# A change to a kernel

A Trainium2 kernel in raw Bass. Each change is traced through the code before it is run; then its result is given, and at the end why.

## The inputs

From the reference program:

~~~python
kernel_name = 'mk_gnn_resnorm_d2_gnn_r8_f3c02a'
~~~

The reference program's inputs, by name, type and shape:

~~~text
x: float32 [1250, 768]
src: int32 [40000]
dst: int32 [40000]
edge_type_3: int32 [40000]
node_type_3: int32 [1250]
L0_gnn_W_fc: float32 [64, 64]
L0_gnn_attn_l: float32 [12, 64]
L0_gnn_attn_r: float32 [12, 64]
L0_gnn_W_res: float32 [64, 64]
L1_gnn_node_emb: float32 [3, 128]
L1_gnn_w_rel1: float32 [3, 896, 896]
L1_gnn_w_root1: float32 [896, 896]
L1_gnn_b1: float32 [896]
L1_gnn_w_rel2: float32 [3, 896, 768]
L1_gnn_w_root2: float32 [896, 768]
L1_gnn_b2: float32 [768]
L1_gnn_w_rel3: float32 [3, 768, 768]
L1_gnn_w_root3: float32 [768, 768]
L1_gnn_b3: float32 [768]
~~~

## The kernel

This version passes the check below. Parts that the changes do not touch are left out, as marked.

~~~python
from contextlib import ExitStack
import concourse.bass as bass
from concourse import mybir
ALU = mybir.AluOpType
ACT = mybir.ActivationFunctionType
AX = mybir.AxisListType
F32 = mybir.dt.float32
F32R = mybir.dt.float32r
BF16 = mybir.dt.bfloat16
FP16 = mybir.dt.float16
I32 = mybir.dt.int32
U16 = mybir.dt.uint16
N = 1250
T = 125
NT = N // T
E = 40000
CH = 125
NCH = E // CH
CG = 4
REM_B = 16
NRUN = NCH // CG
EQ = 4
EJ = NCH // EQ
R = 3
WD = 25
NW = N // WD
WT = T // WD
KEY = R * WD
BANK = NT // 2
MAGIC = 12582912.0
EXACT = 4096.0
H = 12
HD = 64
D = H * HD
KX = D // 128
D1 = D + 128
SLOPE = 0.2
EPS = 1e-5
NOEDGE = 1e30
CAP = 1e10
ROWS = [(0, 418), (418, 416), (834, 416)]
def count_matrices(nc, io, dram, csum, nbr, score_cols, ident):
    with ExitStack() as ctx:
        sb = lambda name, shape, dt: ctx.enter_context(nc.sbuf_tensor(name, shape, dt))
        ps = lambda name, shape, dt: ctx.enter_context(nc.psum_tensor(name, shape, dt))
        sem = lambda name: ctx.enter_context(nc.semaphore(name))
# ... lines 47 to 80 left out
        rows = sb("score_rows", [2 * H, T], F32)
# ... lines 82 to 93 left out
        half = sem("csum_half"); summed = sem("summed"); turned_c = sem("turned_c"); tp_free = sem("tp_free")
        magic = sem("magic"); csum_kept = sem("csum_kept")
        w_in = sem("w_in"); cleared = sem("cleared"); small_turned = sem("small_turned")
# ... lines 97 to 99 left out
        def tile_staged(eng, tt, b):
            eng.wait_ge(evac[0], (tt * WT + (3, WT)[b]) * 2)
            eng.wait_ge(evac[1], (tt * WT + (2, WT)[b]) * 2)
        def run_range(eng, w):
            return (eng.value_load(tab[0:1, 0, bass.ds(w, 1)], min_val=0, max_val=NRUN - 1),
                    eng.value_load(tab[0:1, 1, bass.ds(w, 1)], min_val=1, max_val=NRUN))
# ... lines 106 to 151 left out
        def _(pool):
            nc.gpsimd.memset(u[:], 0.0).then_inc(cleared, 1)
            nc.gpsimd.memset(wresT[:], 0.0).then_inc(cleared, 1)
            nc.gpsimd.iota(iota_rem[:], [[1, T], [0, REM_B]], channel_multiplier=0, allow_small_or_imprecise_dtypes=True).then_inc(consts, 1)
            nc.gpsimd.iota(iota_key[:], [[R * N, NT], [N, R], [1, WD]], channel_multiplier=0, allow_small_or_imprecise_dtypes=True).then_inc(consts, 1)
            nc.gpsimd.iota(minus_w[:], [[-WD, NW]], channel_multiplier=0, allow_small_or_imprecise_dtypes=True).then_inc(consts, 1)
            nc.gpsimd.iota(num[:, 0], [[1, NRUN]], base=1, channel_multiplier=0, allow_small_or_imprecise_dtypes=True).then_inc(consts, 1)
            nc.gpsimd.iota(num[:, 1], [[-1, NRUN]], base=NRUN, channel_multiplier=0, allow_small_or_imprecise_dtypes=True).then_inc(consts, 1)
            nc.gpsimd.iota(wst[:], [[WD - 1, 2]], channel_multiplier=WD, allow_small_or_imprecise_dtypes=True).then_inc(consts, 1)
            nc.gpsimd.memset(oh_rem[:, T], 1.0).then_inc(consts, 1)
            nc.gpsimd.memset(nob[:], NOEDGE).then_inc(consts, 1)
            nc.gpsimd.memset(zero[:], 0.0).then_inc(consts, 1)
            with pool.Fori(0, NT // 2) as tt:
                for b in range(2):
                    tile_staged(pool, tt, b)
                    g = tt * 2 + b
                    pool.wait_ge(csum_kept, g)
                    pool.wait_ge(turned_c, g)
                    nc.gpsimd.tensor_tensor(csf[:], stage[0:T, b, 0], stage[0:T, b, 1], ALU.add).then_inc(half, 1)
                    pool.wait_ge(half, g + 1)
                    nc.gpsimd.tensor_tensor(csf[:], csf[:], stage[0:T, b, 2], ALU.add).then_inc(summed, 1)
# ... lines 173 to 398 left out
def identity(nc, ident):
    with nc.semaphore("id_zero") as id_zero, nc.semaphore("id_done") as id_done, nc.Block() as block:
        @block.gpsimd
        def _(pool):
            nc.gpsimd.memset(ident[:], 0.0).then_inc(id_zero, 1)
            pool.wait_ge(id_zero, 1)
            nc.gpsimd.affine_select(out=ident[:], in_=ident[:], compare_op=ALU.not_equal, fill=1.0, base=0,
                                    pattern=[[-1, 128]], channel_multiplier=1).then_inc(id_done, 1)
def attention_maxima(nc, io, dram, x, res, nbr, ident):
    with ExitStack() as ctx:
        sb = lambda name, shape, dt: ctx.enter_context(nc.sbuf_tensor(name, shape, dt))
        sem = lambda name: ctx.enter_context(nc.semaphore(name))
# ... lines 411 to 413 left out
        rows = sb("rows_b2", [H, 4, N], F32)
        pm = ctx.enter_context(nc.psum_tensor("pm", [128, 3, 512], F32))
# ... lines 416 to 420 left out
        def _(sp):
            sp.dma_start(rows[:, 0], dram["scores"][1]).then_inc(a2_in, 16)
            for h in range(H):
                if h >= 2:
                    sp.wait_ge(maxed, (h - 1) * NT)
                sp.dma_start(a1[:, h % 2], dram["scores"][0, h:h + 1, :].to_broadcast([T, N])).then_inc(a1_in[h % 2], 16)
                if h == 1:
                    sp.dma_start(x, io["x"].rearrange("(t p) f -> p t f", p=T)).then_inc(x_in, 16)
                    sp.dma_start(res[:], dram["res"].rearrange("(t p) f -> p t f", p=T)).then_inc(x_in, 16)
            sp.wait_ge(x_in, 32)
            sp.wait_ge(dv, 6)
            sp.dma_start(dram["uv"].rearrange("m h n -> h m n"), rows[:, 2:4]).then_inc(uv_out, 16)
            sp.wait_ge(uv_out, 16)
        @block.vector
        def _(dve):
            for h in range(H):
                dve.wait_ge(a1_in[h % 2], (h // 2 + 1) * 16)
                for t in range(NT):
                    if h or t >= 2:
                        dve.wait_ge(maxed, h * NT + t - 1)
                    nc.vector.tensor_tensor_reduce(junk[:, t % 2], a1[:, h % 2], nbr[:, t], 1.0, -3e38,
                                                   ALU.subtract, ALU.max, tops[:, t, h:h + 1]).then_inc(maxed, 1)
            dve.wait_ge(turned, 1)
            for m, k in enumerate((4, 4, 2)):
                nc.vector.tensor_copy(rows[:, 1, m * 4 * T:(m * 4 + k) * T], pm[0:H, m, 0:k * T]).then_inc(dv, 1)
            dve.wait_ge(dv, 3)
            dve.wait_ge(a2_in, 16)
            nc.vector.tensor_tensor(rows[:, 2], rows[:, 0], rows[:, 1], ALU.add).then_inc(dv, 1)
            dve.wait_ge(dv, 4)
            nc.vector.scalar_tensor_tensor(out=rows[:, 1], in0=rows[:, 2], scalar=SLOPE, in1=rows[:, 2],
                                           op0=ALU.mult, op1=ALU.max).then_inc(dv, 1)
            dve.wait_ge(dv, 5)
            nc.vector.tensor_tensor(rows[:, 2], rows[:, 0], rows[:, 1], ALU.subtract)
            nc.vector.scalar_tensor_tensor(out=rows[:, 3], in0=rows[:, 0], scalar=SLOPE, in1=rows[:, 1],
                                           op0=ALU.mult, op1=ALU.subtract).then_inc(dv, 1)
        @block.tensor
        def _(pe):
            pe.wait_ge(maxed, H * NT)
            for t in range(NT):
                ins = nc.tensor.transpose(pm[0:H, t // 4, (t % 4) * T:(t % 4 + 1) * T], tops[:, t, :], ident[0:T, 0:T])
            ins.then_inc(turned, 1)
def attention_sum(nc, io, dram, x, res, score_cols, csum, ident):
    with ExitStack() as ctx:
        sb = lambda name, shape, dt: ctx.enter_context(nc.sbuf_tensor(name, shape, dt))
        ps = lambda name, shape, dt: ctx.enter_context(nc.psum_tensor(name, shape, dt))
        sem = lambda name: ctx.enter_context(nc.semaphore(name))
        uv = sb("uv", [T, 2, 2, N], F32)
        ex = sb("ex", [T, 2, 2, N], F32)
        pw = sb("pw", [T, 2, N], F32)
# ... lines 470 to 477 left out
        w_in = sem("w_in3"); w_clear = sem("w_clear"); w_turned = sem("w_turned"); w_kept = sem("w_kept")
# ... lines 479 to 486 left out
        def _(sp):
            sp.dma_start(wfc[:], io["L0_gnn_W_fc"]).then_inc(w_in, 16)
            with sp.Fori(0, H // 2) as hh:
                for b in range(2):
                    sp.wait_ge(uv_used[b], hh)
                    for m in range(2):
                        sp.dma_start(uv[:, b, m], dram["uv"][m, bass.ds(hh * 2 + b, 1), :].to_broadcast([T, N])
                                     ).then_inc(uv_in[b], 16)
        @block.gpsimd
        def _(pool):
            nc.gpsimd.memset(wfcT[:], 0.0).then_inc(w_clear, 1)
            nc.gpsimd.memset(xh[:], 1.0).then_inc(w_clear, 1)
            pool.wait_ge(w_clear, 2)
            with pool.Fori(0, H // 2) as hh:
                for b in range(2):
                    pool.wait_ge(o_full[b], hh)
                    nc.gpsimd.tensor_copy(xh[:, b, :, 0:HD], x[:, :, bass.ds((hh * 2 + b) * HD, HD)]
                                          ).then_inc(xh_ready[b], 1)
        @block.scalar
        def _(act):
            def keep_sum(hh, b):
                act.wait_ge(o_full[b], hh + 1)
                act.wait_ge(f_full, hh * 2 + b)
                for c, (o, w) in enumerate(ROWS):
                    nc.scalar.copy(oT[:, o:o + w], po[:, b, c, 0:w]).then_inc(o_kept, 1)
            def head(hh, b, before=None):
                act.wait_ge(uv_in[b], hh * 32 + 32)
                for s in range(NT):
                    if s == 2 and before:
                        keep_sum(*before)
                    act.wait_ge(p_ready, (hh * 2 + b) * NT + s - (s > 0 or b > 0))
                    for m in range(2):
                        ins = nc.scalar.activation(ex[:, s % 2, m], uv[:, b, m], ACT.Exp,
                                                   bias=score_cols[:, m, s, bass.ds(hh * 2 + b, 1)])
                        ins.then_inc(e_ready, 1)
                nc.scalar.drain().then_inc(uv_used[b], 1)
            run_heads(act, head, keep_sum)
# ... lines 524 to 559 left out
            def turn(hh, b):
                g = hh * 2 + b
                pe.wait_ge(o_kept, g * 3 + 3)
                pe.wait_ge(f_used, g * NT)
                for t in range(NT):
                    ins = nc.tensor.matmul(pf[:, t // 5, (t % 5) * (HD + 1):(t % 5 + 1) * (HD + 1)],
                                           oT[:, t * T:(t + 1) * T], wfcT[:], start=True, stop=True)
                ins.then_inc(f_full, 1)
# ... lines 568 to 586 left out
def norm_tiles(nc, x, res, dram, name):
    with ExitStack() as ctx:
        sb = lambda n, shape, dt: ctx.enter_context(nc.sbuf_tensor(n + name, shape, dt))
        sem = lambda n: ctx.enter_context(nc.semaphore(n + name))
        st = sb("st", [T, NT, 2, 6], F32)
        mv = sb("mv", [T, NT, 2], F32)
        ve = sb("ve", [T, 3, NT], F32)
        added = sem("ln_added"); stats = sem("ln_stats"); aggr = sem("ln_aggr"); ve_s = sem("ln_ve")
        rooted = sem("ln_rooted"); normed = sem("ln_normed"); out_s = sem("ln_out")
        block = ctx.enter_context(nc.Block())
        @block.vector
        def _(dve):
            for t in range(NT):
                nc.vector.scalar_tensor_tensor(out=x[:, t], in0=res[:, t, 0:D], scalar=0.0, in1=x[:, t],
                                               op0=ALU.max, op1=ALU.add).then_inc(added, 1)
            for t in range(NT):
                dve.wait_ge(added, t + 1)
                for m in range(2):
                    nc.vector.bn_stats(st[:, t, m], x[:, t, m * 384:(m + 1) * 384]).then_inc(stats, 1)
            for t in range(NT):
                dve.wait_ge(stats, 2 * t + 2)
                nc.vector.bn_aggr(mv[:, t], st[:, t]).then_inc(aggr, 1)
            dve.wait_ge(aggr, NT)
            nc.vector.tensor_scalar(ve[:, 0], mv[:, :, 1], EPS, None, ALU.add).then_inc(ve_s, 1)
            dve.wait_ge(rooted, 1)
            nc.vector.reciprocal(ve[:, 2], ve[:, 1]).then_inc(ve_s, 1)
            dve.wait_ge(ve_s, 2)
            for t in range(NT):
                nc.vector.tensor_scalar(x[:, t], x[:, t], mv[:, t, 0:1], ve[:, 2, t:t + 1], ALU.subtract,
                                        ALU.mult).then_inc(normed, 1)
        @block.scalar
        def _(act):
            act.wait_ge(ve_s, 1)
            nc.scalar.activation(ve[:, 1], ve[:, 0], ACT.Sqrt).then_inc(rooted, 1)
        @block.sync
        def _(sp):
            for t in range(NT):
                sp.wait_ge(normed, t + 1)
                sp.dma_start(dram[t * T:(t + 1) * T, :], x[:, t]).then_inc(out_s, 16)
            sp.wait_ge(out_s, 16 * NT)
GP = 2 * T
NG = N // GP
CT_SLOT = [0, 1, 0, 1, 2]
CT_USES = [2, 2, 1]
def node_state(nc, io, dram, h_hi, h_lo, acc, identr, inv, ident):
    with ExitStack() as ctx:
        sb = lambda name, shape, dt: ctx.enter_context(nc.sbuf_tensor(name, shape, dt))
        sem = lambda name: ctx.enter_context(nc.semaphore(name))
        nt = sb("nt", [R, N], I32)
        ntf = sb("ntf", [R, N], F32)
        kind = sb("kind", [R, 1], F32)
        emb = sb("emb", [R, 128], F32)
        part = sb("deg_part", [NT * R, NT, T], F32)
        deg = sb("deg", [NT * R, T], F32)
        pd = ctx.enter_context(nc.psum_tensor("pdeg", [T, 512], F32))
        pe_ = ctx.enter_context(nc.psum_tensor("pemb", [T, 3, 512], F32))
        small_in = sem("small_in"); x_in = [sem(f"x1_in{b}") for b in range(2)]; kinds = sem("kinds")
        dv = sem("dv_c0"); hot = sem("hot"); emb_sum = sem("emb_sum"); emb_in = sem("emb_in"); deg_sum = sem("deg_sum"); deg_turned = sem("deg_turned")
        hi = sem("hi_c0"); lo = sem("lo_c0")
        block = ctx.enter_context(nc.Block())
        @block.sync
        def _(sp):
            sp.dma_start(nt[:], io["node_type_3"].rearrange("(a n) -> a n", a=1).to_broadcast([R, N])).then_inc(small_in, 16)
            sp.dma_start(emb[:], io["L1_gnn_node_emb"]).then_inc(small_in, 16)
            sp.dma_start(part[:], dram["deg"].rearrange("t (r s d) -> (t r) s d", r=R, s=NT)).then_inc(small_in, 16)
            for b in range(2):
                sp.dma_start(acc[:, b * 5:b * 5 + 5, 0:D],
                             dram["x1"][b * 5 * T:(b + 1) * 5 * T, :].rearrange("(t p) f -> p t f", p=T)).then_inc(x_in[b], 16)
        @block.gpsimd
        def _(pool):
            nc.gpsimd.iota(kind[:], [[0, 1]], channel_multiplier=1, allow_small_or_imprecise_dtypes=True).then_inc(kinds, 1)
        @block.tensor
        def _(pe):
            pe.wait_ge(deg_sum, 1)
            nc.tensor.transpose(pd[:, 0:NT * R], deg[:], ident[0:NT * R, 0:NT * R]).then_inc(deg_turned, 1)
            pe.wait_ge(hot, 1)
            for t in range(NT):
                ins = nc.tensor.matmul(pe_[:, t // 4, (t % 4) * 128:(t % 4 + 1) * 128], ntf[:, t * T:(t + 1) * T],
                                       emb[:], start=True, stop=True)
            ins.then_inc(emb_sum, 1)
        @block.vector
        def _(dve):
            dve.wait_ge(small_in, 48)
            dve.wait_ge(kinds, 1)
            nc.vector.tensor_copy(ntf[:], nt[:]).then_inc(dv, 1)
            dve.wait_ge(dv, 1)
            nc.vector.tensor_scalar(ntf[:], ntf[:], kind[:], None, ALU.is_equal).then_inc(hot, 1)
            nc.vector.tensor_reduce(deg[:], part[:].rearrange("q s d -> q d s"), AX.X, ALU.add).then_inc(deg_sum, 1)
            dve.wait_ge(deg_turned, 1)
            nc.vector.tensor_scalar(inv[:], pd[:, 0:NT * R], 1.0, None, ALU.max).then_inc(dv, 1)
            dve.wait_ge(dv, 2)
            nc.vector.reciprocal(inv[:], inv[:]).then_inc(dv, 1)
            for j in range(2):
                nc.vector.tensor_copy(identr[:, j, j * T:(j + 1) * T], ident[0:T, 0:T])
                nc.vector.tensor_scalar(identr[:, j, (1 - j) * T:(2 - j) * T], ident[0:T, 0:T], 0.0, None, ALU.mult)
            dve.wait_ge(emb_sum, 1)
            for m, k in enumerate((4, 4, 2)):
                nc.vector.tensor_copy(acc[:, m * 4:m * 4 + k, D:D1],
                                      pe_[:, m, 0:k * 128].rearrange("p (t f) -> p t f", t=k)).then_inc(emb_in, 1)
            for t in range(NT):
                dve.wait_ge(hi, t + 1)
                nc.vector.tensor_tensor(h_lo[:, t], acc[:, t], h_hi[:, t].bitcast(F32), ALU.subtract).then_inc(lo, 1)
        @block.scalar
        def _(act):
            act.wait_ge(emb_in, 3)
            for t in range(NT):
                act.wait_ge(x_in[t // 5], 16)
                nc.scalar.copy(h_hi[:, t], acc[:, t]).then_inc(hi, 1)
def rgcn_layer(nc, dram, layer, w_root, w_rel, bias, din, dout, last, bufs):
    h_hi, h_lo, acc, w_hi, w_lo, w_raw, g_hi, g_lo, ct, bc, identr, inv = bufs
    KT = din // 128
    S = NG * KT
    half = dout // 2
    with ExitStack() as ctx:
        sem = lambda name: ctx.enter_context(nc.semaphore(f"{name}_{layer}"))
        pa = ctx.enter_context(nc.psum_tensor(f"pa_{layer}", [128, 2, 512], F32))
        pp = ctx.enter_context(nc.psum_tensor(f"pp_{layer}", [T, 2, 2, 512], F32))
        bias_in = sem("bias_in")
        w_in = [sem(f"w_raw_in{b}") for b in range(2)]
        w_hi_done = sem("w_hi_done"); w_lo_done = sem("w_lo_done")
        ct_in = [sem(f"ct_in{b}") for b in range(3)]
        agg_done = sem("agg_done"); hi_done = sem("g_hi_done"); lo_done = sem("g_lo_done")
        prod_done = sem("prod_done"); out_done = sem("out_done")
        h_hi_done = sem("h_hi_done"); h_lo_done = sem("h_lo_done")
        block = ctx.enter_context(nc.Block())
        w_fills = [(KT + 1) // 2, KT // 2]
        @block.sync
        def _(sp):
            sp.dma_start(bc[:, 0:dout], bias.rearrange("(a n) -> a n", a=1).to_broadcast([T, dout])).then_inc(bias_in, 16)
            def load(q, src, k):
                sp.wait_ge(w_lo_done, q * KT + k - (k > 0))
                sp.dma_start(w_raw[:, k % 2, 0:dout], src).then_inc(w_in[k % 2], 16)
            for k in range(KT):
                load(0, w_root[k * 128:(k + 1) * 128, :], k)
            with sp.Fori(0, R) as r:
                for k in range(KT):
                    load(r + 1, w_rel[bass.ds(r, 1), k * 128:(k + 1) * 128, :].rearrange("a p n -> (a p) n"), k)
        @block.gpsimd
        def _(pool):
            with pool.Fori(0, R) as r:
                for g in range(NG):
                    free = (r * NG + (3, 4, NG + 1, NG + 2, NG)[g]) * KT
                    pool.wait_ge(agg_done, free)
                    pool.dma_start(ct[:, CT_SLOT[g]].bitcast(F32),
                                   dram["ct"][bass.ds(r, 1), g].rearrange("a (s p) d -> (a p) s d", p=T)
                                   ).then_inc(ct_in[CT_SLOT[g]], 16)
        @block.tensor
        def _(pe):
            def aggregate(q, n, root, r):
                g, k = divmod(n, KT)
                pe.wait_ge(lo_done, q * S + n - (n > 0))
                if not root and k == 0:
                    slot = CT_SLOT[g]
                    pe.wait_ge(ct_in[slot], (r * CT_USES[slot] + (g // 2 if slot < 2 else 0) + 1) * 16)
                f = slice(k * 128, (k + 1) * 128)
                if root:
                    pairs = [(h[:, 2 * g + j, f], identr[:, j]) for h in (h_hi, h_lo) for j in range(2)]
                else:
                    pairs = [(h[:, s, f], ct[:, CT_SLOT[g], s]) for s in range(NT) for h in (h_hi, h_lo)]
                for i, (a, b) in enumerate(pairs):
                    ins = nc.tensor.matmul(pa[:, n % 2, 0:GP], a, b, start=i == 0, stop=i == len(pairs) - 1)
                ins.then_inc(agg_done, 1)
            def product(q, n):
                g, k = divmod(n, KT)
                pe.wait_ge(lo_done, q * S + n + 1)
                if g == 0:
                    pe.wait_ge(w_lo_done, q * KT + k + 1)
                if k == 0:
                    pe.wait_ge(out_done, (q * NG + g) * 2)
                for j in range(2):
                    for gm, wm in ((g_hi, w_hi), (g_hi, w_lo), (g_lo, w_hi)):
                        for c in range(2):
                            ins = nc.tensor.matmul(pp[:, j, c, 0:half], gm[:, n % 3, j * T:(j + 1) * T],
                                                   wm[:, k, c * half:(c + 1) * half],
                                                   start=k == 0 and gm is g_hi and wm is w_hi,
                                                   stop=k == KT - 1 and gm is g_lo)
                ins.then_inc(prod_done, 1)
            def sweep(q, root, r=None):
                aggregate(q, 0, root, r)
                for n in range(S):
                    if n + 1 < S:
                        aggregate(q, n + 1, root, r)
                    product(q, n)
            sweep(0, True)
            with pe.Fori(0, R) as r:
                sweep(r + 1, False, r)
        @block.scalar
        def _(act):
            def sweep(q):
                for n in range(S):
                    g, k = divmod(n, KT)
                    if g == 0:
                        b = k % 2
                        act.wait_ge(w_in[b], (q * w_fills[b] + k // 2 + 1) * 16)
                        if not isinstance(q, int):
                            act.wait_ge(prod_done, (q * NG - 1) * KT + k + 1)
                        nc.scalar.copy(w_hi[:, k, 0:dout], w_raw[:, b, 0:dout]).then_inc(w_hi_done, 1)
                    act.wait_ge(agg_done, q * S + n + 1)
                    act.wait_ge(prod_done, q * S + (n - 2 if n >= 3 else 0))
                    nc.scalar.copy(g_hi[:, n % 3], pa[:, n % 2, 0:GP]).then_inc(hi_done, 1)
            sweep(0)
            with act.Fori(0, R) as r:
                sweep(r + 1)
            if not last:
                for t in range(NT):
                    act.wait_ge(out_done, 2 * R * NG + t + 1)
                    nc.scalar.activation(h_hi[:, t, 0:dout], acc[:, t, 0:dout], ACT.Relu).then_inc(h_hi_done, 1)
        @block.vector
        def _(dve):
            dve.wait_ge(bias_in, 16)
            def output(q, g, root, r):
                dve.wait_ge(prod_done, (q * NG + g + 1) * KT)
                for j in range(2):
                    t = 2 * g + j
                    at = acc[:, t, 0:dout].rearrange("p (c n) -> p c n", c=2)
                    if root:
                        nc.vector.tensor_tensor(at, pp[:, j, :, 0:half], bc[:, 0:dout].rearrange("p (c n) -> p c n", c=2),
                                                ALU.add).then_inc(out_done, 1)
                    else:
                        nc.vector.scalar_tensor_tensor(out=at, in0=pp[:, j, :, 0:half],
                                                       scalar=inv[:, bass.ds(r + t * R, 1)],
                                                       in1=at, op0=ALU.mult, op1=ALU.add).then_inc(out_done, 1)
            def sweep(q, root, r=None):
                for n in range(S):
                    g, k = divmod(n, KT)
                    if g == 0:
                        dve.wait_ge(w_hi_done, q * KT + k + 1)
                        nc.vector.tensor_tensor(w_lo[:, k, 0:dout], w_raw[:, k % 2, 0:dout],
                                                w_hi[:, k, 0:dout].bitcast(F32), ALU.subtract).then_inc(w_lo_done, 1)
                    dve.wait_ge(hi_done, q * S + n + 1)
                    nc.vector.tensor_tensor(g_lo[:, n % 3], pa[:, n % 2, 0:GP], g_hi[:, n % 3].bitcast(F32),
                                            ALU.subtract).then_inc(lo_done, 1)
                    if k == 0 and g > 0:
                        output(q, g - 1, root, r)
                output(q, NG - 1, root, r)
            sweep(0, True)
            with dve.Fori(0, R) as r:
                sweep(r + 1, False, r)
            if not last:
                for t in range(NT):
                    dve.wait_ge(h_hi_done, t + 1)
                    nc.vector.scalar_tensor_tensor(out=h_lo[:, t, 0:dout], in0=acc[:, t, 0:dout], scalar=0.0,
                                                   in1=h_hi[:, t, 0:dout].bitcast(F32), op0=ALU.max,
                                                   op1=ALU.subtract).then_inc(h_lo_done, 1)
def load_rows(nc, x, dram):
    with nc.semaphore("x_back") as x_back, nc.Block() as block:
        @block.sync
        def _(sp):
            sp.dma_start(x[:], dram.rearrange("(t p) f -> p t f", p=T)).then_inc(x_back, 16)
            sp.wait_ge(x_back, 16)
def build(nc, io, out):
    dram = {name: nc.dram_tensor("s_" + name, list(shape), F32, kind="Internal").ap() for name, shape in {
# ... lines 839 to 841 left out
    sb = nc.sbuf_tensor
    with sb("ident", [128, 128], F32) as ident:
# ... lines 844 to 852 left out
        with sb("acc", [T, NT, D1], F32) as acc:
            with ExitStack() as ctx:
                t = lambda name, shape, dt=F32: ctx.enter_context(nc.sbuf_tensor(name, shape, dt))
# ... lines 856 to 859 left out
                node_state(nc, io, dram, h_hi, h_lo, acc, identr, inv, ident)
                bufs = (h_hi, h_lo, acc, t("w_hi", [128, D1 // 128, D1], F32R), t("w_lo", [128, D1 // 128, D1], F32R),
                        t("w_raw", [128, 2, D1]), t("g_hi", [128, 3, GP], F32R), t("g_lo", [128, 3, GP], F32R),
                        t("ct_in", [T, 3, NT, GP], F32R), t("bias_rows", [T, D1]), identr, inv)
                for n, (din, dout) in enumerate(((D1, D1), (D1, D), (D, D))):
                    rgcn_layer(nc, dram, n + 1, io[f"L1_gnn_w_root{n + 1}"], io[f"L1_gnn_w_rel{n + 1}"],
                               io[f"L1_gnn_b{n + 1}"], din, dout, n == 2, bufs)
# ... lines 867 to 869 left out
_INS = ["x", "src", "dst", "edge_type_3", "node_type_3", "L0_gnn_W_fc", "L0_gnn_attn_l", "L0_gnn_attn_r",
        "L0_gnn_W_res", "L1_gnn_node_emb", "L1_gnn_w_rel1", "L1_gnn_w_root1", "L1_gnn_b1", "L1_gnn_w_rel2",
        "L1_gnn_w_root2", "L1_gnn_b2", "L1_gnn_w_rel3", "L1_gnn_w_root3", "L1_gnn_b3"]
def kernel(**inputs):
# ... lines 874 to 878 left out
    io = {n: nc.dram_tensor(f"in_{n}_dram", arrays[f"in_{n}_dram"].shape,
                            mybir.dt.from_np(arrays[f"in_{n}_dram"].dtype), kind="ExternalInput").ap() for n in _INS}
    out = nc.dram_tensor("out_0_dram", (N, D), F32, kind="ExternalOutput").ap()
# ... lines 882 to 884 left out
~~~

## The check

Each version is built for the chip and then run in the instruction-level simulator with its race detector on. The run must end, and the outputs must be finite and agree with the reference within bounds. A version can fail by a data race, a semaphore race, a deadlock, NaN or inf, wrong values, a read of memory that it has not written, or a refusal by the build. The simulator fills memory that was never written with NaN and refuses most reads of bytes that still belong to an earlier tile.

## Change 1, to the kernel above

~~~diff
--- before.py
+++ after.py
@@ -628,25 +628,27 @@
 NG = N // GP
 CT_SLOT = [0, 1, 0, 1, 2]
 CT_USES = [2, 2, 1]
-def node_state(nc, io, dram, h_hi, h_lo, acc, identr, inv, ident):
+def node_state(nc, io, dram, h_hi, h_lo, acc, hot, embT, identr, inv, many, ident):
     with ExitStack() as ctx:
         sb = lambda name, shape, dt: ctx.enter_context(nc.sbuf_tensor(name, shape, dt))
         sem = lambda name: ctx.enter_context(nc.semaphore(name))
-        nt = sb("nt", [R, N], I32)
-        ntf = sb("ntf", [R, N], F32)
-        kind = sb("kind", [R, 1], F32)
+        nt = sb("nt", [T, NT], I32)
+        ntf = sb("ntf", [T, NT], F32)
+        kind = sb("kind", [T, NT, R], F32)
         emb = sb("emb", [R, 128], F32)
         part = sb("deg_part", [NT * R, NT, T], F32)
         deg = sb("deg", [NT * R, T], F32)
-        pd = ctx.enter_context(nc.psum_tensor("pdeg", [T, 512], F32))
-        pe_ = ctx.enter_context(nc.psum_tensor("pemb", [T, 3, 512], F32))
+        top_col = sb("top_col", [T, 1], F32)
+        top = sb("top", [1, 1], F32)
+        pd = ctx.enter_context(nc.psum_tensor("pdeg", [128, 512], F32))
         small_in = sem("small_in"); x_in = [sem(f"x1_in{b}") for b in range(2)]; kinds = sem("kinds")
-        dv = sem("dv_c0"); hot = sem("hot"); emb_sum = sem("emb_sum"); emb_in = sem("emb_in"); deg_sum = sem("deg_sum"); deg_turned = sem("deg_turned")
+        dv = sem("dv_c0"); deg_sum = sem("deg_sum"); deg_turned = sem("deg_turned"); most_in = sem("most_in")
         hi = sem("hi_c0"); lo = sem("lo_c0")
         block = ctx.enter_context(nc.Block())
         @block.sync
         def _(sp):
-            sp.dma_start(nt[:], io["node_type_3"].rearrange("(a n) -> a n", a=1).to_broadcast([R, N])).then_inc(small_in, 16)
+            with nc.allow_non_contiguous_dma(reason="1250 numbers"):
+                sp.dma_start(nt[:], io["node_type_3"].rearrange("(t p) -> p t", p=T)).then_inc(small_in, 16)
             sp.dma_start(emb[:], io["L1_gnn_node_emb"]).then_inc(small_in, 16)
             sp.dma_start(part[:], dram["deg"].rearrange("t (r s d) -> (t r) s d", r=R, s=NT)).then_inc(small_in, 16)
             for b in range(2):
@@ -654,180 +656,258 @@
                              dram["x1"][b * 5 * T:(b + 1) * 5 * T, :].rearrange("(t p) f -> p t f", p=T)).then_inc(x_in[b], 16)
         @block.gpsimd
         def _(pool):
-            nc.gpsimd.iota(kind[:], [[0, 1]], channel_multiplier=1, allow_small_or_imprecise_dtypes=True).then_inc(kinds, 1)
+            nc.gpsimd.iota(kind[:], [[0, NT], [1, R]], channel_multiplier=0, allow_small_or_imprecise_dtypes=True).then_inc(kinds, 1)
         @block.tensor
         def _(pe):
+            pe.wait_ge(small_in, 48)
+            nc.tensor.transpose(pd[:, 64:64 + R], emb[:], ident[0:R, 0:R])
             pe.wait_ge(deg_sum, 1)
-            nc.tensor.transpose(pd[:, 0:NT * R], deg[:], ident[0:NT * R, 0:NT * R]).then_inc(deg_turned, 1)
-            pe.wait_ge(hot, 1)
-            for t in range(NT):
-                ins = nc.tensor.matmul(pe_[:, t // 4, (t % 4) * 128:(t % 4 + 1) * 128], ntf[:, t * T:(t + 1) * T],
-                                       emb[:], start=True, stop=True)
-            ins.then_inc(emb_sum, 1)
+            nc.tensor.transpose(pd[0:T, 0:NT * R], deg[:], ident[0:NT * R, 0:NT * R]).then_inc(deg_turned, 1)
+            pe.wait_ge(most_in, 1)
+            nc.tensor.transpose(pd[0:1, 128:128 + T], top_col[:], ident[0:T, 0:T]).then_inc(deg_turned, 1)
         @block.vector
         def _(dve):
             dve.wait_ge(small_in, 48)
             dve.wait_ge(kinds, 1)
             nc.vector.tensor_copy(ntf[:], nt[:]).then_inc(dv, 1)
             dve.wait_ge(dv, 1)
-            nc.vector.tensor_scalar(ntf[:], ntf[:], kind[:], None, ALU.is_equal).then_inc(hot, 1)
+            nc.vector.tensor_tensor(hot[:], kind[:], ntf[:, :, None].to_broadcast([T, NT, R]), ALU.is_equal)
             nc.vector.tensor_reduce(deg[:], part[:].rearrange("q s d -> q d s"), AX.X, ALU.add).then_inc(deg_sum, 1)
             dve.wait_ge(deg_turned, 1)
-            nc.vector.tensor_scalar(inv[:], pd[:, 0:NT * R], 1.0, None, ALU.max).then_inc(dv, 1)
+            nc.vector.tensor_copy(embT[:], pd[:, 64:64 + R])
+            nc.vector.tensor_reduce(top_col[:], pd[0:T, 0:NT * R], AX.X, ALU.max).then_inc(most_in, 1)
+            nc.vector.tensor_scalar(inv[:], pd[0:T, 0:NT * R], 1.0, None, ALU.max).then_inc(dv, 1)
             dve.wait_ge(dv, 2)
             nc.vector.reciprocal(inv[:], inv[:]).then_inc(dv, 1)
             for j in range(2):
                 nc.vector.tensor_copy(identr[:, j, j * T:(j + 1) * T], ident[0:T, 0:T])
                 nc.vector.tensor_scalar(identr[:, j, (1 - j) * T:(2 - j) * T], ident[0:T, 0:T], 0.0, None, ALU.mult)
-            dve.wait_ge(emb_sum, 1)
-            for m, k in enumerate((4, 4, 2)):
-                nc.vector.tensor_copy(acc[:, m * 4:m * 4 + k, D:D1],
-                                      pe_[:, m, 0:k * 128].rearrange("p (t f) -> p t f", t=k)).then_inc(emb_in, 1)
+            dve.wait_ge(deg_turned, 2)
+            nc.vector.tensor_reduce(top[:], pd[0:1, 128:128 + T], AX.X, ALU.max).then_inc(dv, 1)
+            dve.wait_ge(dv, 4)
+            nc.vector.tensor_scalar(many[:], top[:], EXACT, None, ALU.is_gt)
             for t in range(NT):
                 dve.wait_ge(hi, t + 1)
-                nc.vector.tensor_tensor(h_lo[:, t], acc[:, t], h_hi[:, t].bitcast(F32), ALU.subtract).then_inc(lo, 1)
+                nc.vector.tensor_tensor(h_lo[:, t, 0:D], acc[:, t, 0:D], h_hi[:, t, 0:D].bitcast(F32),
+                                        ALU.subtract).then_inc(lo, 1)
         @block.scalar
         def _(act):
-            act.wait_ge(emb_in, 3)
             for t in range(NT):
                 act.wait_ge(x_in[t // 5], 16)
-                nc.scalar.copy(h_hi[:, t], acc[:, t]).then_inc(hi, 1)
-def rgcn_layer(nc, dram, layer, w_root, w_rel, bias, din, dout, last, bufs):
-    h_hi, h_lo, acc, w_hi, w_lo, w_raw, g_hi, g_lo, ct, bc, identr, inv = bufs
-    KT = din // 128
-    S = NG * KT
-    half = dout // 2
+                nc.scalar.copy(h_hi[:, t, 0:D], acc[:, t, 0:D]).then_inc(hi, 1)
+class Plan:
+    def __init__(self, n, din, dout, before=None):
+        self.n, self.dout, self.half = n, dout, dout // 2
+        self.typed = n == 0
+        self.KT = din // 128
+        self.S = NG * self.KT
+        self.fills = [(self.KT + 1) // 2, self.KT // 2]
+        self.before = before
+        self.steps = before.steps + (R + 1) * before.S if before else 0
+        self.weights = before.weights + (R + 1) * before.KT if before else 0
+        self.filled = [before.filled[b] + (R + 1) * before.fills[b] if before else 0 for b in range(2)]
+        self.outs = n * (R + 1) * NT
+        self.turned = (n - 1) * NT
+PLANS = []
+for _n, (_din, _dout) in enumerate(((D1, D1), (D1, D), (D, D))):
+    PLANS.append(Plan(_n, _din, _dout, PLANS[-1] if PLANS else None))
+def rgcn_layers(nc, io, dram, bufs):
+    h_hi, h_lo, hot, embT, acc, w_hi, w_lo, w_raw, g_hi, g_lo, ct, bc, identr, inv, many = bufs
     with ExitStack() as ctx:
-        sem = lambda name: ctx.enter_context(nc.semaphore(f"{name}_{layer}"))
-        pa = ctx.enter_context(nc.psum_tensor(f"pa_{layer}", [128, 2, 512], F32))
-        pp = ctx.enter_context(nc.psum_tensor(f"pp_{layer}", [T, 2, 2, 512], F32))
+        sem = lambda name: ctx.enter_context(nc.semaphore(name))
+        pa = ctx.enter_context(nc.psum_tensor("pa", [128, 2, 512], F32))
+        pp = ctx.enter_context(nc.psum_tensor("pp", [T, 2, 2, 512], F32))
+        pw = ctx.enter_context(nc.psum_tensor("pw", [R, 2, 512], F32))
         bias_in = sem("bias_in")
         w_in = [sem(f"w_raw_in{b}") for b in range(2)]
-        w_hi_done = sem("w_hi_done"); w_lo_done = sem("w_lo_done")
+        w_hi_done = sem("w_hi_done"); w_lo_done = sem("w_lo_done"); emb_w = sem("emb_w")
         ct_in = [sem(f"ct_in{b}") for b in range(3)]
         agg_done = sem("agg_done"); hi_done = sem("g_hi_done"); lo_done = sem("g_lo_done")
         prod_done = sem("prod_done"); out_done = sem("out_done")
         h_hi_done = sem("h_hi_done"); h_lo_done = sem("h_lo_done")
         block = ctx.enter_context(nc.Block())
-        w_fills = [(KT + 1) // 2, KT // 2]
         @block.sync
         def _(sp):
-            sp.dma_start(bc[:, 0:dout], bias.rearrange("(a n) -> a n", a=1).to_broadcast([T, dout])).then_inc(bias_in, 16)
-            def load(q, src, k):
-                sp.wait_ge(w_lo_done, q * KT + k - (k > 0))
-                sp.dma_start(w_raw[:, k % 2, 0:dout], src).then_inc(w_in[k % 2], 16)
-            for k in range(KT):
-                load(0, w_root[k * 128:(k + 1) * 128, :], k)
-            with sp.Fori(0, R) as r:
-                for k in range(KT):
-                    load(r + 1, w_rel[bass.ds(r, 1), k * 128:(k + 1) * 128, :].rearrange("a p n -> (a p) n"), k)
+            def load(L, q, src, k):
+                sp.wait_ge(w_lo_done, L.weights + q * L.KT + k - (k > 0))
+                sp.dma_start(w_raw[:, k % 2, 0:L.dout], src).then_inc(w_in[k % 2], 16)
+            for L in PLANS:
+                w_root, w_rel = io[f"L1_gnn_w_root{L.n + 1}"], io[f"L1_gnn_w_rel{L.n + 1}"]
+                if L.before:
+                    sp.wait_ge(out_done, L.before.outs + NT)
+                sp.dma_start(bc[:, 0:L.dout], io[f"L1_gnn_b{L.n + 1}"].rearrange("(a n) -> a n", a=1)
+                             .to_broadcast([T, L.dout])).then_inc(bias_in, 16)
+                for k in range(L.KT):
+                    load(L, 0, w_root[k * 128:(k + 1) * 128, :], k)
+                with sp.Fori(0, R) as r:
+                    for k in range(L.KT):
+                        load(L, r + 1, w_rel[bass.ds(r, 1), k * 128:(k + 1) * 128, :].rearrange("a p n -> (a p) n"), k)
         @block.gpsimd
         def _(pool):
-            with pool.Fori(0, R) as r:
-                for g in range(NG):
-                    free = (r * NG + (3, 4, NG + 1, NG + 2, NG)[g]) * KT
-                    pool.wait_ge(agg_done, free)
-                    pool.dma_start(ct[:, CT_SLOT[g]].bitcast(F32),
-                                   dram["ct"][bass.ds(r, 1), g].rearrange("a (s p) d -> (a p) s d", p=T)
-                                   ).then_inc(ct_in[CT_SLOT[g]], 16)
+            for L in PLANS:
+                with pool.Fori(0, R) as r:
+                    for g in range(NG):
+                        pool.wait_ge(agg_done, L.steps + (r * NG + (3, 4, NG + 1, NG + 2, NG)[g]) * L.KT)
+                        pool.dma_start(ct[:, CT_SLOT[g]].bitcast(F32),
+                                       dram["ct"][bass.ds(r, 1), g].rearrange("a (s p) d -> (a p) s d", p=T)
+                                       ).then_inc(ct_in[CT_SLOT[g]], 16)
         @block.tensor
         def _(pe):
-            def aggregate(q, n, root, r):
-                g, k = divmod(n, KT)
-                pe.wait_ge(lo_done, q * S + n - (n > 0))
-                if not root and k == 0:
+            f32 = lambda ap: ap.bitcast(F32)
+            def aggregate(L, q, n, r, exact):
+                g, k = divmod(n, L.KT)
+                pe.wait_ge(lo_done, L.steps + q * L.S + n - (n > 0))
+                if r is None and k == 0 and L.before:
+                    pe.wait_ge(h_lo_done, L.turned + 2 * g + 2)
+                if r is not None and k == 0:
                     slot = CT_SLOT[g]
-                    pe.wait_ge(ct_in[slot], (r * CT_USES[slot] + (g // 2 if slot < 2 else 0) + 1) * 16)
+                    fill = (L.n * R + r) * CT_USES[slot] + (g // 2 if slot < 2 else 0)
+                    pe.wait_ge(ct_in[slot], (fill + 1) * 16)
                 f = slice(k * 128, (k + 1) * 128)
-                if root:
-                    pairs = [(h[:, 2 * g + j, f], identr[:, j]) for h in (h_hi, h_lo) for j in range(2)]
+                typed = L.typed and k == L.KT - 1
+                rows = R if typed else 128
+                left = (lambda s: [hot[:, s]]) if typed else (lambda s: [h_hi[:, s, f], h_lo[:, s, f]])
+                if r is None:
+                    pairs = [(h, identr[:, j]) for j in range(2) for h in left(2 * g + j)]
                 else:
-                    pairs = [(h[:, s, f], ct[:, CT_SLOT[g], s]) for s in range(NT) for h in (h_hi, h_lo)]
+                    pairs = [(h, ct[:, CT_SLOT[g], s]) for s in range(NT) for h in left(s)]
                 for i, (a, b) in enumerate(pairs):
-                    ins = nc.tensor.matmul(pa[:, n % 2, 0:GP], a, b, start=i == 0, stop=i == len(pairs) - 1)
+                    if not exact:
+                        a, b = f32(a), f32(b)
+                    ins = nc.tensor.matmul(pa[0:rows, n % 2, 0:GP], a, b, start=i == 0, stop=i == len(pairs) - 1)
                 ins.then_inc(agg_done, 1)
-            def product(q, n):
-                g, k = divmod(n, KT)
-                pe.wait_ge(lo_done, q * S + n + 1)
+            def product(L, q, n, r, exact):
+                g, k = divmod(n, L.KT)
+                typed = L.typed and k == L.KT - 1
+                if g == 0 and typed:
+                    b = k % 2
+                    pe.wait_ge(w_in[b], (L.filled[b] + q * L.fills[b] + k // 2 + 1) * 16)
+                    if r is not None:
+                        pe.wait_ge(w_lo_done, L.weights + q * L.KT)
+                    for c in range(2):
+                        ins = nc.tensor.matmul(pw[:, c, 0:L.half], embT[:], w_raw[:, b, c * L.half:(c + 1) * L.half],
+                                               start=True, stop=True)
+                    ins.then_inc(emb_w, 1)
+                pe.wait_ge(lo_done, L.steps + q * L.S + n + 1)
                 if g == 0:
-                    pe.wait_ge(w_lo_done, q * KT + k + 1)
+                    pe.wait_ge(w_lo_done, L.weights + q * L.KT + k + 1)
                 if k == 0:
-                    pe.wait_ge(out_done, (q * NG + g) * 2)
+                    pe.wait_ge(out_done, L.outs + (q * NG + g) * 2)
+                rows = R if typed else 128
+                parts = [(g_hi, w_hi), (g_hi, w_lo), (g_lo, w_hi)]
+                if typed and exact:
+                    parts.pop()
                 for j in range(2):
-                    for gm, wm in ((g_hi, w_hi), (g_hi, w_lo), (g_lo, w_hi)):
+                    for i, (gm, wm) in enumerate(parts):
                         for c in range(2):
-                            ins = nc.tensor.matmul(pp[:, j, c, 0:half], gm[:, n % 3, j * T:(j + 1) * T],
-                                                   wm[:, k, c * half:(c + 1) * half],
-                                                   start=k == 0 and gm is g_hi and wm is w_hi,
-                                                   stop=k == KT - 1 and gm is g_lo)
+                            ins = nc.tensor.matmul(pp[:, j, c, 0:L.half], gm[0:rows, n % 3, j * T:(j + 1) * T],
+                                                   wm[0:rows, k, c * L.half:(c + 1) * L.half],
+                                                   start=k == 0 and i == 0, stop=k == L.KT - 1 and i == len(parts) - 1)
                 ins.then_inc(prod_done, 1)
-            def sweep(q, root, r=None):
-                aggregate(q, 0, root, r)
-                for n in range(S):
-                    if n + 1 < S:
-                        aggregate(q, n + 1, root, r)
-                    product(q, n)
-            sweep(0, True)
-            with pe.Fori(0, R) as r:
-                sweep(r + 1, False, r)
+            def sweep(L, q, r=None, exact=True):
+                aggregate(L, q, 0, r, exact)
+                for n in range(L.S):
+                    if n + 1 < L.S:
+                        aggregate(L, q, n + 1, r, exact)
+                    product(L, q, n, r, exact)
+            big = pe.value_load(many[0:1, 0:1], min_val=0, max_val=1)
+            for L in PLANS:
+                sweep(L, 0)
+                with pe.Fori(0, R) as r:
+                    with pe.If_eq(big, 0):
+                        sweep(L, r + 1, r)
+                    with pe.Else():
+                        sweep(L, r + 1, r, False)
         @block.scalar
         def _(act):
-            def sweep(q):
-                for n in range(S):
-                    g, k = divmod(n, KT)
+            def turn(L, g):
+                for t in range(2 * g, 2 * g + 2):
+                    act.wait_ge(agg_done, L.steps)
+                    act.wait_ge(out_done, L.outs - NT + t + 1)
+                    nc.scalar.activation(h_hi[:, t, 0:L.before.dout], acc[:, t, 0:L.before.dout],
+                                         ACT.Relu).then_inc(h_hi_done, 1)
+            def sweep(L, q):
+                root = isinstance(q, int)
+                for n in range(L.S):
+                    g, k = divmod(n, L.KT)
                     if g == 0:
                         b = k % 2
-                        act.wait_ge(w_in[b], (q * w_fills[b] + k // 2 + 1) * 16)
-                        if not isinstance(q, int):
-                            act.wait_ge(prod_done, (q * NG - 1) * KT + k + 1)
-                        nc.scalar.copy(w_hi[:, k, 0:dout], w_raw[:, b, 0:dout]).then_inc(w_hi_done, 1)
-                    act.wait_ge(agg_done, q * S + n + 1)
-                    act.wait_ge(prod_done, q * S + (n - 2 if n >= 3 else 0))
-                    nc.scalar.copy(g_hi[:, n % 3], pa[:, n % 2, 0:GP]).then_inc(hi_done, 1)
-            sweep(0)
-            with act.Fori(0, R) as r:
-                sweep(r + 1)
-            if not last:
-                for t in range(NT):
-                    act.wait_ge(out_done, 2 * R * NG + t + 1)
-                    nc.scalar.activation(h_hi[:, t, 0:dout], acc[:, t, 0:dout], ACT.Relu).then_inc(h_hi_done, 1)
+                        if root and L.before:
+                            P = L.before
+                            act.wait_ge(prod_done, L.steps - P.KT + min(k, P.KT - 1) + 1)
+                        if not root:
+                            act.wait_ge(prod_done, L.steps + (q * NG - 1) * L.KT + k + 1)
+                        if L.typed and k == L.KT - 1:
+                            act.wait_ge(emb_w, q + 1)
+                            nc.scalar.copy(w_hi[0:R, k, 0:L.dout].rearrange("p (c n) -> p c n", c=2),
+                                           pw[:, :, 0:L.half]).then_inc(w_hi_done, 1)
+                        else:
+                            act.wait_ge(w_in[b], (L.filled[b] + q * L.fills[b] + k // 2 + 1) * 16)
+                            nc.scalar.copy(w_hi[:, k, 0:L.dout], w_raw[:, b, 0:L.dout]).then_inc(w_hi_done, 1)
+                    if root and L.before and k == 0 and g == 0:
+                        turn(L, 0)
+                    if root and L.before and k == 2 and g + 1 < NG:
+                        turn(L, g + 1)
+                    rows = R if L.typed and k == L.KT - 1 else 128
+                    act.wait_ge(agg_done, L.steps + q * L.S + n + 1)
+                    act.wait_ge(prod_done, L.steps + q * L.S + (n - 2 if n >= 3 else 0))
+                    nc.scalar.copy(g_hi[0:rows, n % 3], pa[0:rows, n % 2, 0:GP]).then_inc(hi_done, 1)
+            for L in PLANS:
+                sweep(L, 0)
+                with act.Fori(0, R) as r:
+                    sweep(L, r + 1)
         @block.vector
         def _(dve):
-            dve.wait_ge(bias_in, 16)
-            def output(q, g, root, r):
-                dve.wait_ge(prod_done, (q * NG + g + 1) * KT)
+            def turn(L, g):
+                for t in range(2 * g, 2 * g + 2):
+                    dve.wait_ge(h_hi_done, L.turned + t + 1)
+                    P = L.before
+                    nc.vector.scalar_tensor_tensor(out=h_lo[:, t, 0:P.dout], in0=acc[:, t, 0:P.dout], scalar=0.0,
+                                                   in1=h_hi[:, t, 0:P.dout].bitcast(F32), op0=ALU.max,
+                                                   op1=ALU.subtract).then_inc(h_lo_done, 1)
+            def output(L, q, g, r):
+                dve.wait_ge(prod_done, L.steps + (q * NG + g + 1) * L.KT)
                 for j in range(2):
                     t = 2 * g + j
-                    at = acc[:, t, 0:dout].rearrange("p (c n) -> p c n", c=2)
-                    if root:
-                        nc.vector.tensor_tensor(at, pp[:, j, :, 0:half], bc[:, 0:dout].rearrange("p (c n) -> p c n", c=2),
+                    at = acc[:, t, 0:L.dout].rearrange("p (c n) -> p c n", c=2)
+                    if r is None:
+                        if j == 0 and g == 0:
+                            dve.wait_ge(bias_in, 16 * (L.n + 1))
+                        nc.vector.tensor_tensor(at, pp[:, j, :, 0:L.half],
+                                                bc[:, 0:L.dout].rearrange("p (c n) -> p c n", c=2),
                                                 ALU.add).then_inc(out_done, 1)
                     else:
-                        nc.vector.scalar_tensor_tensor(out=at, in0=pp[:, j, :, 0:half],
+                        nc.vector.scalar_tensor_tensor(out=at, in0=pp[:, j, :, 0:L.half],
                                                        scalar=inv[:, bass.ds(r + t * R, 1)],
                                                        in1=at, op0=ALU.mult, op1=ALU.add).then_inc(out_done, 1)
-            def sweep(q, root, r=None):
-                for n in range(S):
-                    g, k = divmod(n, KT)
+            def sweep(L, q, r=None):
+                for n in range(L.S):
+                    g, k = divmod(n, L.KT)
                     if g == 0:
-                        dve.wait_ge(w_hi_done, q * KT + k + 1)
-                        nc.vector.tensor_tensor(w_lo[:, k, 0:dout], w_raw[:, k % 2, 0:dout],
-                                                w_hi[:, k, 0:dout].bitcast(F32), ALU.subtract).then_inc(w_lo_done, 1)
-                    dve.wait_ge(hi_done, q * S + n + 1)
-                    nc.vector.tensor_tensor(g_lo[:, n % 3], pa[:, n % 2, 0:GP], g_hi[:, n % 3].bitcast(F32),
-                                            ALU.subtract).then_inc(lo_done, 1)
+                        dve.wait_ge(w_hi_done, L.weights + q * L.KT + k + 1)
+                        if L.typed and k == L.KT - 1:
+                            halves = lambda ap: ap.rearrange("p (c n) -> p c n", c=2)
+                            nc.vector.tensor_tensor(halves(w_lo[0:R, k, 0:L.dout]), pw[:, :, 0:L.half],
+                                                    halves(w_hi[0:R, k, 0:L.dout].bitcast(F32)),
+                                                    ALU.subtract).then_inc(w_lo_done, 1)
+                        else:
+                            nc.vector.tensor_tensor(w_lo[:, k, 0:L.dout], w_raw[:, k % 2, 0:L.dout],
+                                                    w_hi[:, k, 0:L.dout].bitcast(F32), ALU.subtract).then_inc(w_lo_done, 1)
+                    if r is None and L.before and k == 0 and g == 0:
+                        turn(L, 0)
+                    if r is None and L.before and k == 2 and g + 1 < NG:
+                        turn(L, g + 1)
+                    rows = R if L.typed and k == L.KT - 1 else 128
+                    dve.wait_ge(hi_done, L.steps + q * L.S + n + 1)
+                    nc.vector.tensor_tensor(g_lo[0:rows, n % 3], pa[0:rows, n % 2, 0:GP],
+                                            g_hi[0:rows, n % 3].bitcast(F32), ALU.subtract).then_inc(lo_done, 1)
                     if k == 0 and g > 0:
-                        output(q, g - 1, root, r)
-                output(q, NG - 1, root, r)
-            sweep(0, True)
-            with dve.Fori(0, R) as r:
-                sweep(r + 1, False, r)
-            if not last:
-                for t in range(NT):
-                    dve.wait_ge(h_hi_done, t + 1)
-                    nc.vector.scalar_tensor_tensor(out=h_lo[:, t, 0:dout], in0=acc[:, t, 0:dout], scalar=0.0,
-                                                   in1=h_hi[:, t, 0:dout].bitcast(F32), op0=ALU.max,
-                                                   op1=ALU.subtract).then_inc(h_lo_done, 1)
+                        output(L, q, g - 1, r)
+                output(L, q, NG - 1, r)
+            for L in PLANS:
+                sweep(L, 0)
+                with dve.Fori(0, R) as r:
+                    sweep(L, r + 1, r)
 def load_rows(nc, x, dram):
     with nc.semaphore("x_back") as x_back, nc.Block() as block:
         @block.sync
@@ -857,13 +937,14 @@
                 h_lo = t("h_lo", [T, NT, D1], F32R)
                 identr = t("identr", [T, 2, GP], F32R)
                 inv = t("inv", [T, NT * R])
-                node_state(nc, io, dram, h_hi, h_lo, acc, identr, inv, ident)
-                bufs = (h_hi, h_lo, acc, t("w_hi", [128, D1 // 128, D1], F32R), t("w_lo", [128, D1 // 128, D1], F32R),
-                        t("w_raw", [128, 2, D1]), t("g_hi", [128, 3, GP], F32R), t("g_lo", [128, 3, GP], F32R),
-                        t("ct_in", [T, 3, NT, GP], F32R), t("bias_rows", [T, D1]), identr, inv)
-                for n, (din, dout) in enumerate(((D1, D1), (D1, D), (D, D))):
-                    rgcn_layer(nc, dram, n + 1, io[f"L1_gnn_w_root{n + 1}"], io[f"L1_gnn_w_rel{n + 1}"],
-                               io[f"L1_gnn_b{n + 1}"], din, dout, n == 2, bufs)
+                hot = t("hot", [T, NT, R], F32R)
+                embT = t("embT", [128, R])
+                many = t("many", [1, 1], I32)
+                node_state(nc, io, dram, h_hi, h_lo, acc, hot, embT, identr, inv, many, ident)
+                rgcn_layers(nc, io, dram, (
+                    h_hi, h_lo, hot, embT, acc, t("w_hi", [128, D1 // 128, D1], F32R), t("w_lo", [128, D1 // 128, D1], F32R),
+                    t("w_raw", [128, 2, D1]), t("g_hi", [128, 3, GP], F32R), t("g_lo", [128, 3, GP], F32R),
+                    t("ct_in", [T, 3, NT, GP], F32R), t("bias_rows", [T, D1]), identr, inv, many))
             with sb("x1", [T, NT, D], F32) as x1:
                 load_rows(nc, x1, dram["x1"])
                 norm_tiles(nc, x1, acc, out, "_2")
~~~

### Trace

1. The hunks in order.
 - `node_state` signature and tensors: `nt`/`ntf` become [T, NT], `kind` [T, NT, R]. `top_col` and `top` are new, `pe_` is gone, and `pd` is now [128, 512] F32, one bank.
 - Its DMA: `nt` is loaded with partition = node in tile.
 - Its Pool and TensorE code: a new iota, and three transposes into `pd` at columns 64:67, 0:30 and 128:253, with `deg_turned` reaching 2 and a new semaphore `most_in`.
 - Its VectorE code: `hot`, `embT`, `top_col`, `top` and `many`. ScalarE splits only columns 0:D.
 - `Plan`/`rgcn_layers`: one block for three layers, cumulative counts, `pw`, `emb_w`, the turn of h moved into the root sweep, and `If_eq`/`Else` on TensorE.
 - `build`: allocates `hot`, `embT`, `many`. Parts of `build` are left out.

2. Small inputs. Do the three `small_in` DMAs complete before use? TensorE and VectorE both wait for 48, the full count. `kind` is covered by `kinds` and `ntf` by `dv` 1. `hot` is written in full as [125, 10, 3] in the earlier block. Columns D:D1 of `acc` are no longer loaded, but layer 0 uses `hot` for k = 6 and its root output writes `acc[:, t, 0:896]` before any relational read. These bytes have writers.

3. VectorE counts on `dv`: copy 1, `inv` max 2, reciprocal 3, `top` reduce 4. The waits are 1, 2 and 4. `many` follows `wait_ge(dv, 4)`, and int32 output in SBUF holds 0 or 1. The value is loaded in the next block, so the count is sound.

4. Bank use of `pd`. A [128, 512] F32 tensor takes 2048 bytes per partition, one bank for all three transposes. Before the change the matmuls that ran beside VectorE's reads went to `pe_`, a separate tensor. Among the TensorE lines now are:
 - `transpose(pd[:, 64:64 + R], ...)`
 - `transpose(pd[0:T, 0:NT * R], ...).then_inc(deg_turned, 1)`
 - `pe.wait_ge(most_in, 1)`
 - `transpose(pd[0:1, 128:128 + T], top_col[:], ...)`

 The first two finish before `deg_turned` reaches 1, as matmuls complete in program order, so `embT` and `top_col` read a quiet bank.

5. Is the third transpose also apart from the VectorE reads? VectorE issues `tensor_reduce(top_col[:], pd[0:T, 0:NT * R], ...).then_inc(most_in, 1)` and directly behind it `tensor_scalar(inv[:], pd[0:T, 0:NT * R], 1.0, None, ALU.max).then_inc(dv, 1)`. `most_in` is 1 when the reduce is complete. At that moment TensorE may start writing partition 0, columns 128:253, while `inv` reads partitions 0 to 124, columns 0:30, of the same bank. TensorE never waits on `dv`, and VectorE does not wait for `deg_turned` 2 until after the `inv` and `identr` work. No chain orders the pair either way. The bytes are disjoint, but the Trainium skill's PSUM page says that a TensorE write and a VectorE read of one bank and quadrant collide even at disjoint columns, and asks for semaphores by bank and quadrant. Quadrant 0 is shared, so this stays open as a bank conflict.

6. The `top` reduce after `deg_turned` 2 reads `pd` when no TensorE write is left. That access is ordered.

7. PSUM space in `rgcn_layers`: `pa` 2 banks, `pp` 4, `pw` 2, total 8 of 8. `pd` belongs to a closed scope. It fits exactly.

8. SBUF space, per partition: `acc`, `h_hi`, `h_lo` 3 × 35840 = 107520; `w_hi` + `w_lo` 50176; `w_raw` 7168; `g_hi` + `g_lo` 6000; `ct` 30000; bias 3584; `identr` 2000; `inv` 120; `ident` 512. The sum is 207080, and `hot` 120, `embT` 12 and `many` 4 give 207216 against about 212,800. Allocation lines of `build` are left out, so only the growth of 136 bytes is certain, and it is small.

9. Typed weights, layer 0, k = 6, q = 0. TensorE issues aggregate(7), needing `lo_done` 6, then the `pw` matmuls of product(6), `emb_w` 1. ScalarE waits for `emb_w` 1 and writes `w_hi[0:3, 6]`; VectorE follows on `w_hi_done` 7. Could product(6) block this? Its wait for `lo_done` 7 comes after the `pw` matmuls, and lo step 5 needs nothing from product(6). No cycle.
 For q = 1 the `pw` write waits for `w_lo_done` 7, after both readers. SP's next slot-0 load waits for the same 7, reached after TensorE read `w_raw`.

10. Layer counts. `steps` is 0, 4·35 = 140, 280; `weights` 0, 28, 56; `filled` slot 0 is 0, 16, 32 and slot 1 0, 12, 24; `outs` 0, 40, 80; `turned` for layers 1 and 2 is 0 and 10. The first `w_hi` write of layer 1 waits for `prod_done` 140 − 7 + 0 + 1 = 134, the last group's k = 0 product. The last, k = 6, waits for 140. In layer 2 k = 5 waits for 280 − 7 + 6 = 279. These match the last readers.

11. The turn. Layer 1, tile 0: ScalarE waits for `agg_done` 140 and `out_done` 31, VectorE for `h_hi_done` 1, and TensorE's aggregate(0) for `h_lo_done` 2. Group 1 is turned at n = 2, before aggregate(7) needs 4. Group 4 is turned at g = 3, k = 2. Does the new root output overwrite `acc` too early? Output g runs at n = (g + 1)·KT on VectorE, after its turn of g, which had waited for ScalarE's read. Ordered.

12. `ct` and bias. Layer 1, r = 0, g = 0 waits for `agg_done` 140 + 21, past the prior use; the fill number for slot 0 is 3·2 = 6, threshold 112, which is the seventh fill. For r = 2, g = 4 in layer 2, slot 2: fill 8, threshold 144, the ninth. The bias reload waits for `out_done` 10 or 50, after the previous root outputs.

13. Branches. Both arms of `If_eq` issue the same increments. With `exact`, the typed product drops `g_lo`. `hot` is 0 or 1 and counts up to `EXACT` are intended to have no remainder. The builder's handling of the branch is not shown and carries no verdict.

14. Forecast. The cumulative counts, `pw` and the turns hold. The fault is the third transpose into the bank of `pd` while the `inv` `tensor_scalar` may read it. It lies in `node_state`, before any layer, and nothing orders it. The expected report is a race on PSUM, provided the detector works by bank.

Verdict before the run: it fails with a data race (chance of passing: 22 in 100).

### Result

The version was refused by the build.

~~~text
ValueError: Tensor name 'pw' already used (TensorDebugInfo(tensor_name='pw', format='NHC', shape=VecI64([125, 2, 1250])))
  line 963, in kernel: build(nc, io, out)
  line 944, in build: rgcn_layers(nc, io, dram, (
  line 720, in rgcn_layers: pw = ctx.enter_context(nc.psum_tensor("pw", [R, 2, 512], F32))
~~~

## Trying a fix

The message says that a tensor named 'pw' already exists, with shape [125, 2, 1250], when line 720 asks for `nc.psum_tensor("pw", [R, 2, 512], F32)`. The shape is that of `sb("pw", [T, 2, N], F32)` in `attention_sum`, as T is 125 and N 1250. That scope is closed, but its name stays taken, so this is no memory overlap. The change's new line sets it off. Renaming the new tensor leaves the older function alone. The semaphores lost their `_{layer}` suffix in the same rewrite, and a suffix is restored. Behind this lies a refusal at `pe.If_eq(big, 0)`: `value_load` gives a RuntimeValue, where that call needs a RegisterHandle. A condition built from the value serves instead, one for each arm.

~~~diff
--- before.py
+++ after.py
@@ -715,8 +715,8 @@
     h_hi, h_lo, hot, embT, acc, w_hi, w_lo, w_raw, g_hi, g_lo, ct, bc, identr, inv, many = bufs
     with ExitStack() as ctx:
-        sem = lambda name: ctx.enter_context(nc.semaphore(name))
+        sem = lambda name: ctx.enter_context(nc.semaphore(f"{name}_c1"))
         pa = ctx.enter_context(nc.psum_tensor("pa", [128, 2, 512], F32))
         pp = ctx.enter_context(nc.psum_tensor("pp", [T, 2, 2, 512], F32))
-        pw = ctx.enter_context(nc.psum_tensor("pw", [R, 2, 512], F32))
+        pw = ctx.enter_context(nc.psum_tensor("p_emb_w", [R, 2, 512], F32))
         bias_in = sem("bias_in")
         w_in = [sem(f"w_raw_in{b}") for b in range(2)]
@@ -815,7 +815,7 @@
                 sweep(L, 0)
                 with pe.Fori(0, R) as r:
-                    with pe.If_eq(big, 0):
+                    with pe.If(big < 1):
                         sweep(L, r + 1, r)
-                    with pe.Else():
+                    with pe.If(big > 0):
                         sweep(L, r + 1, r, False)
         @block.scalar
~~~

A fresh name lets the build pass line 720. `big` is 0 or 1, so exactly one of the two conditions holds and each pass of the loop issues one sweep, with the same increments as before. The main risk is whether the engine offers `If` and takes a compared value. After that, the third transpose into `pd` still shares a bank with the `inv` read, though not its bytes. PSUM stays at 8 banks. Chance of passing: 42 in 100.

The patched version failed with a data race.

~~~text
PsumBankConflict: PSUM bank conflict (core 0): PE WRITE(pdeg) and the earlier DVE READ(pdeg) both use PSUM bank 0, partitions 0-31, and nothing orders them: the earlier instruction is DVE instruction #1258 and engine PE is only synchronized with DVE instructions through #1257. Two engines may not access one 2048-byte PSUM bank within the same 32-partition quadrant at the same time, reads included and whether or not their bytes overlap (here partitions 0-124 on DVE and 0-0 on PE): the bank is one single-ported RAM per partition and the hardware does not arbitrate. On trn2 the NEFF runs to completion and NRT reports TRAINIUM_NC_ERROR_TYPE_PSUM_COLLISION (NRT_EXEC_COMPLETED_WITH_ERR, code 1004), a colliding read can return corrupted data and a colliding Activation or DVE write is mostly dropped; measured for every pairing of a PE write, an Activation read or write and a DVE read or write in one block, clean across quadrants and across banks. Order the two with a semaphore wait, or put them on different banks. (neuron-cc's scheduler fences such pairs, in a pass concourse does not run; Ti
~~~

### A second try, on top of the first

The name fault and the branch fault are gone: the build accepted both patches. Another fault that they hid now shows, the one found in step 5 of the trace. PE's write into `pdeg` is the transpose to `pd[0:1, 128:128 + T]`, partition 0. The earlier DVE read, #1258, is the `inv` `tensor_scalar` over `pd[0:T, 0:NT * R]`, partitions 0-124. PE's only guard is `most_in` 1, carried by the `top_col` reduce, #1257, one instruction too early. A repair can order the transpose after #1258. That instruction brings `dv` to 2, so TensorE can wait for `dv` 2 as well. The third `dv` increment follows VectorE's own wait for 2, so it is ordered after the counted ones. The message's end is cut.

~~~diff
--- before.py
+++ after.py
@@ -665,4 +665,5 @@
             nc.tensor.transpose(pd[0:T, 0:NT * R], deg[:], ident[0:NT * R, 0:NT * R]).then_inc(deg_turned, 1)
             pe.wait_ge(most_in, 1)
+            pe.wait_ge(dv, 2)
             nc.tensor.transpose(pd[0:1, 128:128 + T], top_col[:], ident[0:T, 0:T]).then_inc(deg_turned, 1)
         @block.vector
~~~

With `dv` at 2 every earlier VectorE read of `pd` has finished, and the next one waits for `deg_turned` 2, so the bank has one user at a time. No cycle arises, since VectorE reaches `inv` on `deg_turned` 1 alone. In `rgcn_layers` the waits keep `pa`, `pp` and `p_emb_w` apart by bank. The remaining risk lies in the two conditional arms at run time and the numeric bounds. Chance of passing: 77 in 100.

The patched version passed the check.

The pass confirms that the name, the conditions and the wait for `dv` 2 suffice together; the patched version was not run on a chip. The wait cures the bank conflict, giving up only the overlap of the third transpose with the `inv` read. "on `deg_turned` 1 alone" is false: VectorE also waits for `small_in`, `kinds` and `dv` 1. None of these waits needs the third transpose, so there is still no cycle. No printed result shows the refusal at `pe.If_eq`, and the semaphore suffix was not tested alone.

## Why change 1 failed

Two rules decide the case. By the build's message, a tensor name passed as a string to `sbuf_tensor` or `psum_tensor`, as here, can be used once in a whole build: neither the exit of an `ExitStack` nor the other memory frees it. The passing kernel had no such PSUM tensor, and its layer tensors carried a suffix, `pa_{layer}` and `pp_{layer}`.

The second rule, from the conflict message and the Trainium skill's page "PSUM — Partial Sum Buffer", is that two engines' accesses to one bank and quadrant need an order even at disjoint bytes. Before the change `pd` took one transpose, which VectorE awaited through `deg_turned` before it read. The matmuls that could run beside that read wrote `pe_`, which lay in other banks.

On a chip. The build refuses this version, so no program exists and nothing reaches a chip.

The trace in hindsight. Step 7 is true but left out a check. It says "`pa` 2 banks, `pp` 4, `pw` 2, total 8 of 8", which is correct as space, but the name string passed to `psum_tensor` was never compared with names elsewhere. The printed `sb("pw", [T, 2, N], F32)` in `attention_sum` shows the clash. Names such as `sb(n + name, shape, dt)` in `norm_tiles` and `f"pa_{layer}"` hint that repeated names need a suffix.

Step 14 is false as a forecast of the reported failure, since the build refused the name before any run. Its claim that `pw` holds is false for the same reason. Its ground, step 5, holds: once the build went through, the check reported that very pair as a bank conflict. The counts in steps 8 to 12 hold when recounted.

To carry over. When a change adds or renames a tensor, or drops a suffix from its name, compare the name string with every tensor name printed for the whole build, including those in scopes already closed and in the other memory. A refusal by the build clears nothing that a run would judge, so keep open each race the trace has found.
